# A change to a kernel

A Trainium2 kernel in Tile for eight cores. Each change is traced through the code before it is run; then its result is given, and at the end why.

## The inputs

From the reference program:

~~~python
kernel_name = 'mk_macaron_d1_jaxref_r8_043eac'
_drawn_inputs = setup_float32
def setup_float32(seed: int=0):
    np.random.seed(seed)
    _w = jnp.asarray
    def _L0_attn_setup():
        import jax, jax.numpy as jnp
        import numpy as np
        from jax import lax
        N_EMBD = 128
        N_HEAD = 16
        HEAD_DIM = N_EMBD // N_HEAD
        EPS = 1e-06
        B, T = (4, 256)
        def _feature_map(x):
            return jax.nn.elu(x) + 1.0
        key = jax.random.key(0)
        ks = jax.random.split(key, 5)
        scale = 1.0 / np.sqrt(N_EMBD)
        return {'x': jax.random.normal(ks[0], (B, T, N_EMBD), jnp.float32), 'W_attn': jax.random.normal(ks[1], (N_EMBD, 3 * N_EMBD), jnp.float32) * scale, 'b_attn': jax.random.normal(ks[2], (3 * N_EMBD,), jnp.float32) * 0.01, 'W_proj': jax.random.normal(ks[3], (N_EMBD, N_EMBD), jnp.float32) * scale, 'b_proj': jax.random.normal(ks[4], (N_EMBD,), jnp.float32) * 0.01}
    _L0_attn_in = _L0_attn_setup()
    def _L0_ffn_setup():
        import jax, jax.numpy as jnp
        import numpy as np
        B, S = (4, 64)
        H = 128
        I = 352
        E = 8
        K = 2
        IS = 176
        key = jax.random.key(0)
        ks = jax.random.split(key, 8)
        def init(k, shape, fan_in):
            return (jax.random.normal(k, shape, jnp.float32) / np.sqrt(fan_in)).astype(jnp.float32)
        return {'hidden_states': jax.random.normal(ks[0], (B, S, H), jnp.float32), 'gate_w': init(ks[1], (H, E), H), 'Wg': init(ks[2], (E, H, I), H), 'Wu': init(ks[3], (E, H, I), H), 'Wd': init(ks[4], (E, I, H), I), 'Sg': init(ks[5], (H, IS), H), 'Su': init(ks[6], (H, IS), H), 'Sd': init(ks[7], (IS, H), IS)}
    _L0_ffn_in = _L0_ffn_setup()
    _d = {'L0_attn_x': _L0_attn_in['x'], 'L0_attn_W_attn': _L0_attn_in['W_attn'], 'L0_attn_b_attn': _L0_attn_in['b_attn'], 'L0_attn_W_proj': _L0_attn_in['W_proj'], 'L0_attn_b_proj': _L0_attn_in['b_proj'], 'L0_ffn_gate_w': _L0_ffn_in['gate_w'], 'L0_ffn_Wg': _L0_ffn_in['Wg'], 'L0_ffn_Wu': _L0_ffn_in['Wu'], 'L0_ffn_Wd': _L0_ffn_in['Wd'], 'L0_ffn_Sg': _L0_ffn_in['Sg'], 'L0_ffn_Su': _L0_ffn_in['Su'], 'L0_ffn_Sd': _L0_ffn_in['Sd']}
    _x0 = _d['L0_attn_x']
    _d['L0_attn_x'] = jax.random.normal(jax.random.fold_in(jax.random.key(0), 1), (32, 256, 128), dtype=_x0.dtype)
    del _x0
    return _d
def setup_float32(seed=0):
    import zlib
    import numpy as np
    out = dict(_drawn_inputs(seed))
    spreads = {}
    factors = {'L0_attn_b_attn': 3.526, 'L0_attn_b_proj': 3.795}
    for name, (base, spread) in spreads.items():
        noise = np.random.default_rng([zlib.crc32(name.encode()), seed]).standard_normal(out[name].shape)
        drawn = base * np.exp(spread * noise) if base else spread * noise
        out[name] = jnp.asarray(drawn.astype(out[name].dtype))
    for name, factor in factors.items():
        out[name] = (out[name] * factor).astype(out[name].dtype)
    return out
def setup_inputs():
    return {k: jnp.asarray(v).astype(jnp.bfloat16) for k, v in setup_float32(0).items()}
~~~

## The kernel

This version passes the check below.

~~~python
from concourse import bass, mybir
F32 = mybir.dt.float32
BF = mybir.dt.bfloat16
ALU = mybir.AluOpType
ACT = mybir.ActivationFunctionType
AX = mybir.AxisListType
def input_shard_spec():
    return {"L0_attn_x": (("core_a", "core_b", "hbm"), None, None)}
def kernel(tc, ins, outs):
    nc = tc.nc
    out = outs[0]
    x_d = ins["L0_attn_x"]
    E, H, I = ins["L0_ffn_Wg"].shape
    IS = ins["L0_ffn_Sg"].shape[1]
    NTOK = x_d.shape[0] * x_d.shape[1]
    NT = NTOK // 128
    NB = NT // 2
    EI = E * I
    TOT = EI + IS
    NI = (TOT + 127) // 128
    NR = EI // 128
    PAD = NI * 128
    NS = NI // 2
    NH, HD = 16, 8
    from contextlib import ExitStack
    with ExitStack() as es:
        cst = es.enter_context(tc.tile_pool(name="cst", bufs=1))
        wk = es.enter_context(tc.tile_pool(name="wk", bufs=2))
        xp = es.enter_context(tc.tile_pool(name="xp", bufs=3))
        hp = es.enter_context(tc.tile_pool(name="hp", bufs=6))
        sgp = es.enter_context(tc.tile_pool(name="sgp", bufs=14))
        pg = es.enter_context(tc.tile_pool(name="pg", bufs=2, space=bass.MemoryType.PSUM))
        pu = es.enter_context(tc.tile_pool(name="pu", bufs=2, space=bass.MemoryType.PSUM))
        po = es.enter_context(tc.tile_pool(name="po", bufs=1, space=bass.MemoryType.PSUM))
        pm = es.enter_context(tc.tile_pool(name="pm", bufs=3, space=bass.MemoryType.PSUM))
        dr = es.enter_context(tc.tile_pool(name="dr", bufs=3, space=bass.MemoryType.DRAM))
        xb = cst.tile([128, NT, 128], BF, name="xb")
        xf = x_d[:, :, :].flatten_outer_dims().rearrange("(t p) h -> p t h", p=128)
        Wg = cst.tile([128, PAD], BF, name="Wg")
        Wu = cst.tile([128, PAD], BF, name="Wu")
        Wd = cst.tile([128, NI, 128], BF, name="Wd")
        gw = cst.tile([128, E], BF, name="gw")
        Wa = cst.tile([128, 3 * H], BF, name="Wa")
        Wp = cst.tile([128, H], BF, name="Wp")
        ba = cst.tile([128, 3 * H], BF, name="ba")
        bp = cst.tile([128, H], BF, name="bp")
        nc.sync.dma_start(out=xb[:, 0:2, :], in_=xf[:, 0:2, :])
        nc.scalar.dma_start(out=gw[:], in_=ins["L0_ffn_gate_w"][:, :])
        nc.sync.dma_start(out=xb[:, 2:NT, :], in_=xf[:, 2:NT, :])
        nc.scalar.dma_start(out=Wg[:, 0:EI].rearrange("h (e i) -> h e i", e=E),
                            in_=ins["L0_ffn_Wg"][:, :, :].rearrange("e h i -> h e i"))
        nc.sync.dma_start(out=Wu[:, 0:EI].rearrange("h (e i) -> h e i", e=E),
                          in_=ins["L0_ffn_Wu"][:, :, :].rearrange("e h i -> h e i"))
        nc.sync.dma_start(out=Wg[:, EI:TOT], in_=ins["L0_ffn_Sg"][:, :])
        nc.sync.dma_start(out=Wu[:, EI:TOT], in_=ins["L0_ffn_Su"][:, :])
        ident = cst.tile([128, 128], BF, name="ident")
        nc.gpsimd.memset(ident[:], 1.0)
        nc.gpsimd.affine_select(out=ident[:], in_=ident[:], pattern=[[-1, 128]], compare_op=ALU.is_equal,
                                fill=0.0, base=0, channel_multiplier=1)
        mhalf = cst.tile([128, 8], F32, name="mhalf")
        nc.gpsimd.memset(mhalf[:], -0.5)
        jmat = cst.tile([128, 128], BF, name="jmat")
        nc.vector.memset(jmat[:], 1.0 / 128)
        warm = cst.tile([128, 1], F32, name="warm")
        nc.scalar.activation(out=warm[:], in_=mhalf[:, 0:1], func=ACT.Silu)
        NCP = 3
        ccp = [cst.tile([128, 2, 128], BF, name=f"ccp{k}") for k in range(NCP)]
        for k in range(NCP):
            nc.vector.memset(ccp[k][:], 0.0)
        pgw = pm.tile([128, E], F32, name="pgw", tag="m")
        nc.tensor.matmul(pgw[:], jmat[:], gw[:], start=True, stop=True)
        gc = cst.tile([128, E], F32, name="gc")
        nc.vector.tensor_sub(out=gc[:], in0=gw[:], in1=pgw[:])
        gch = cst.tile([128, E], BF, name="gch")
        nc.vector.tensor_copy(out=gch[:], in_=gc[:])
        gcl = cst.tile([128, E], BF, name="gcl")
        nc.vector.tensor_sub(out=gcl[:], in0=gc[:], in1=gch[:])
        cross = {}
        for t in range(NR):
            e0, e1 = (128 * t) // I, (128 * t + 127) // I
            if e0 != e1:
                cross[t] = (e0, e1, e1 * I - 128 * t)
        cidx = {t: k for k, t in enumerate(cross)}
        Wx = cst.tile([128, max(1, len(cross)), 2, 128], BF, name="Wx")
        bd = cst.tile([128, NH], F32, name="bd")
        jm = cst.tile([128, 4], F32, name="jm")
        tri = cst.tile([128, 128], BF, name="tri")
        ones = cst.tile([128, 256], BF, name="ones")
        mone = cst.tile([128, 1], F32, name="mone")
        def late_setup():
            nc.vector.memset(Wx[:], 0.0)
            nc.vector.memset(Wg[:, TOT:PAD], 0.0)
            nc.vector.memset(Wu[:, TOT:PAD], 0.0)
            nc.vector.memset(Wd[:, NI - 1, :], 0.0)
            nc.vector.memset(ba[:], 0.0)
            nc.vector.memset(ba[32:33, 0:2 * H], 1.0)
            nc.vector.memset(bp[:], 0.0)
            nc.vector.memset(ones[:], 1.0)
            nc.vector.memset(mone[:], -1.0)
            nc.scalar.dma_start(out=Wd[:, 0:NR, :],
                                in_=ins["L0_ffn_Wd"][:, :, :].flatten_outer_dims().rearrange("(t p) h -> p t h", p=128))
            nc.sync.dma_start(out=Wd[:, NR, :], in_=ins["L0_ffn_Sd"][0:128, :])
            nc.sync.dma_start(out=Wd[0:IS - 128, NR + 1, :], in_=ins["L0_ffn_Sd"][128:IS, :])
            yield
            for k, (t, (e0, e1, sp)) in enumerate(cross.items()):
                nc.gpsimd.tensor_copy(out=Wx[:, k, 0, 0:sp], in_=Wu[:, 128 * t:128 * t + sp])
                nc.gpsimd.tensor_copy(out=Wx[:, k, 1, sp:128], in_=Wu[:, 128 * t + sp:128 * t + 128])
            yield
            nc.sync.dma_start(out=Wa[:], in_=ins["L0_attn_W_attn"][:, :])
            nc.sync.dma_start(out=Wp[:], in_=ins["L0_attn_W_proj"][:, :])
            nc.sync.dma_start(out=ba[0:1, :], in_=ins["L0_attn_b_attn"][:].rearrange("(o f) -> o f", o=1))
            nc.sync.dma_start(out=bp[0:1, :], in_=ins["L0_attn_b_proj"][:].rearrange("(o f) -> o f", o=1))
            nc.gpsimd.memset(tri[:], 1.0)
            nc.gpsimd.affine_select(out=tri[:], in_=tri[:], pattern=[[1, 128]], compare_op=ALU.is_ge,
                                    fill=0.0, base=0, channel_multiplier=-1)
            yield
            nc.gpsimd.memset(bd[:], 1.0)
            nc.gpsimd.affine_select(out=bd[:], in_=bd[:], pattern=[[-HD, NH]], compare_op=ALU.is_ge,
                                    fill=0.0, base=0, channel_multiplier=1)
            nc.gpsimd.affine_select(out=bd[:], in_=bd[:], pattern=[[HD, NH]], compare_op=ALU.is_ge,
                                    fill=0.0, base=HD - 1, channel_multiplier=-1)
            nc.vector.tensor_reduce(out=jm[:], in_=bd[:].rearrange("p (g j) -> p j g", j=4), op=ALU.add, axis=AX.X)
        X0 = [xb[:, 2 * b:2 * b + 2, :] for b in range(NB)]
        X1 = [cst.tile([128, 2, 128], F32, name=f"x1_{b}") for b in range(NB)]
        X2 = [cst.tile([128, 2, 128], F32, name=f"x2_{b}") for b in range(NB)]
        def stats(src):
            st = wk.tile([128, 2, 6], F32, name="st")
            mv = wk.tile([128, 2, 2], F32, name="mv")
            for i in range(2):
                nc.vector.bn_stats(out=st[:, i, :], in_=src[:, i, :])
            for i in range(2):
                nc.vector.bn_aggr(out=mv[:, i, :], in_=st[:, i, :])
            rs = wk.tile([128, 2], F32, name="rs")
            ve = wk.tile([128, 2], F32, name="ve")
            nc.vector.tensor_scalar_add(out=ve[:], in0=mv[:, :, 1], scalar1=1e-5)
            nc.gpsimd.tensor_tensor(out=rs[:], in0=ve[:], in1=mhalf[:, 0:2], op=ALU.pow)
            return mv, rs
        def apply_ln(eng, dst, src, mv, rs):
            for i in range(2):
                eng.tensor_scalar(out=dst[:, i, :], in0=src[:, i, :], scalar1=mv[:, i, 0:1],
                                  scalar2=rs[:, i:i + 1], op0=ALU.subtract, op1=ALU.mult)
        st_all = {}
        def stats_x(b0, b1):
            n = 2 * (b1 - b0)
            st = cst.tile([128, n, 6], F32, name=f"stx{b0}")
            mv = cst.tile([128, n, 2], F32, name=f"mvx{b0}")
            ve = cst.tile([128, n], F32, name=f"vex{b0}")
            rs = cst.tile([128, n], F32, name=f"rsx{b0}")
            for i in range(n):
                nc.vector.bn_stats(out=st[:, i, :], in_=xb[:, 2 * b0 + i, :])
            for i in range(n):
                nc.vector.bn_aggr(out=mv[:, i, :], in_=st[:, i, :])
            nc.vector.tensor_scalar_add(out=ve[:], in0=mv[:, :, 1], scalar1=1e-5)
            nc.gpsimd.tensor_tensor(out=rs[:], in0=ve[:], in1=mhalf[:, 0:n], op=ALU.pow)
            for b in range(b0, b1):
                k = 2 * (b - b0)
                st_all[b] = (mv[:, k:k + 2, :], rs[:, k:k + 2])
        npre = [0]
        def prep(src, raw, res, first=False, xst=None):
            mv, rs = stats(src) if xst is None else st_all[xst]
            yield
            hi = wk.tile([128, 2, 128], BF, name="hi")
            xT = xp.tile([128, 2, 256], BF, name="xT")
            if raw:
                pt = pm.tile([128, 2, 256], BF, name="pt", tag="m")
                for i in range(2):
                    nc.tensor.transpose(pt[:, 1, 128 * i:128 * i + 128], src[:, i, :], ident[:])
                apply_ln(nc.vector, hi, src, mv, rs)
                yield
                for i in range(2):
                    nc.tensor.transpose(pt[:, 0, 128 * i:128 * i + 128], hi[:, i, :], ident[:])
                nc.scalar.copy(out=xT[:], in_=pt[:])
                res["xT"] = xT
                yield
                pl = pm.tile([128, 2, E], F32, name="pl", tag="m")
                for i in range(2):
                    xs = xT[:, 1, 128 * i:128 * i + 128]
                    nc.tensor.matmul(pl[:, i, :], xs, gch[:], start=True, stop=False)
                    nc.tensor.matmul(pl[:, i, :], xs, gcl[:], start=False, stop=True)
            else:
                xn = wk.tile([128, 2, 128], F32, name="xn")
                apply_ln(nc.vector, xn, src, mv, rs)
                yield
                nc.gpsimd.tensor_copy(out=hi[:], in_=xn[:])
                lo = wk.tile([128, 2, 128], BF, name="lo")
                nc.gpsimd.tensor_sub(out=lo[:], in0=xn[:], in1=hi[:])
                yield
                pt = pm.tile([128, 2, 256], BF, name="pt", tag="m")
                for i in range(2):
                    nc.tensor.transpose(pt[:, 0, 128 * i:128 * i + 128], hi[:, i, :], ident[:])
                for i in range(2):
                    nc.tensor.transpose(pt[:, 1, 128 * i:128 * i + 128], lo[:, i, :], ident[:])
                nc.scalar.copy(out=xT[:], in_=pt[:])
                res["xT"] = xT
                yield
                pl = pm.tile([128, 2, E], F32, name="pl", tag="m")
                for i in range(2):
                    nc.tensor.matmul(pl[:, i, :], xT[:, 0, 128 * i:128 * i + 128], gw[:], start=True, stop=False)
                    nc.tensor.matmul(pl[:, i, :], xT[:, 1, 128 * i:128 * i + 128], gw[:], start=False, stop=True)
            mx = wk.tile([128, 2, 8], F32, name="mx")
            for i in range(2):
                nc.vector.max(out=mx[:, i, :], in_=pl[:, i, :])
            sm = wk.tile([128, 2, 1], F32, name="sm")
            nc.vector.tensor_add(out=sm[:], in0=mx[:, :, 0:1], in1=mx[:, :, 1:2])
            z = wk.tile([128, 2, E], F32, name="z")
            nc.vector.scalar_tensor_tensor(out=z[:], in0=sm[:].to_broadcast([128, 2, E]), scalar=-0.5, in1=pl[:],
                                           op0=ALU.mult, op1=ALU.add)
            mk = wk.tile([128, 2, E], F32, name="mk")
            nc.vector.tensor_tensor(out=mk[:], in0=pl[:], in1=mx[:, :, 1:2].to_broadcast([128, 2, E]), op=ALU.is_ge)
            th = wk.tile([128, 2, E], F32, name="th")
            if raw:
                for i in range(2):
                    nc.scalar.activation(out=th[:, i, :], in_=z[:, i, :], func=ACT.Tanh, scale=rs[:, i:i + 1])
            else:
                nc.scalar.activation(out=th[:], in_=z[:], func=ACT.Tanh)
            yield
            cc = ccp[npre[0] % NCP]
            npre[0] += 1
            nc.vector.scalar_tensor_tensor(out=cc[:, :, 0:E], in0=th[:], scalar=1.0, in1=mk[:], op0=ALU.add,
                                           op1=ALU.mult)
            yield
            pc = pm.tile([128, 256], BF, name="pc", tag="m")
            for i in range(2):
                nc.tensor.transpose(pc[:, 128 * i:128 * i + 128], cc[:, i, :], ident[:])
            cT = wk.tile([E, 256], BF, name="cT")
            nc.scalar.mul(out=cT[:], in_=pc[0:E, :], mul=0.5)
            cd = dr.tile([E, 256], BF, name="cd")
            nc.sync.dma_start(out=cd[:], in_=cT[:])
            cb = wk.tile([128, E, 256], BF, name="cb")
            nc.sync.dma_start(out=cb[:], in_=cd[:].partition_broadcast(128))
            yield
            xc = xp.tile([128, E, 256], BF, name="xc")
            res["xc"] = xc
            for e in range(E):
                eng = nc.gpsimd
                if first and e in (0, 1, 3, 5, 6):
                    eng = nc.vector
                eng.tensor_tensor(out=xc[:, e, :], in0=cb[:, e, :], in1=xT[:, 0, :], op=ALU.mult)
                if e % 2 == 1:
                    yield
        def attn(src, dst):
            mv, rs = stats(src)
            yield
            hi = wk.tile([128, 2, 128], BF, name="hia")
            apply_ln(nc.vector, hi, src, mv, rs)
            v1 = wk.tile([128, 2, NH, HD + 1], BF, name="v1")
            nc.gpsimd.memset(v1[:, :, :, HD:HD + 1], 1.0)
            yield
            pt = pm.tile([128, 256], BF, name="pta", tag="m")
            for i in range(2):
                nc.tensor.transpose(pt[:, 128 * i:128 * i + 128], hi[:, i, :], ident[:])
            xT = wk.tile([128, 256], BF, name="xTa")
            nc.scalar.copy(out=xT[:], in_=pt[:])
            yield
            pqk = pm.tile([128, 2, 256], F32, name="pqk", tag="m")
            for c in range(2):
                nc.tensor.matmul(pqk[:, c, :], Wa[:, 128 * c:128 * c + 128], xT[:], start=True, stop=False)
                nc.tensor.matmul(pqk[:, c, :], ba[:, 128 * c:128 * c + 128], ones[:], start=False, stop=True)
            ex = wk.tile([128, 2, 256], F32, name="ex")
            nc.scalar.activation(out=ex[:], in_=pqk[:], func=ACT.Exp, bias=mone[:])
            yield
            pv = pm.tile([128, 2, 128], F32, name="pv", tag="m")
            for i in range(2):
                nc.tensor.matmul(pv[:, i, :], xT[:, 128 * i:128 * i + 128], Wa[:, 256:384], start=True, stop=False)
                nc.tensor.matmul(pv[:, i, :], ones[:, 0:128], ba[:, 256:384], start=False, stop=True)
            phi = wk.tile([128, 2, 256], BF, name="phi")
            nc.vector.scalar_tensor_tensor(out=phi[:], in0=ex[:], scalar=1.0, in1=pqk[:], op0=ALU.min, op1=ALU.max)
            nc.scalar.copy(out=v1[:, :, :, 0:HD], in_=pv[:].rearrange("p i (h d) -> p i h d", h=NH))
            yield
            qm = wk.tile([128, 4, 256], BF, name="qm")
            for j in range(4):
                nc.vector.tensor_scalar_mul(out=qm[:, j, :], in0=phi[:, 0, :], scalar1=jm[:, j:j + 1])
            pk = pm.tile([128, 128], BF, name="pk", tag="m")
            nc.tensor.transpose(pk[:], phi[:, 1, 0:128], ident[:])
            kt = wk.tile([128, 128], BF, name="kt")
            nc.scalar.copy(out=kt[:], in_=pk[:])
            yield
            yb = wk.tile([128, 2, 128], BF, name="yb")
            kv = wk.tile([128, NH, HD + 1], BF, name="kv")
            def norm(py, i):
                dn = wk.tile([128, NH, 1], F32, name="dn")
                nc.vector.tensor_scalar_add(out=dn[:], in0=py[:, :, HD:HD + 1], scalar1=1e-6)
                rd = wk.tile([128, NH, 1], F32, name="rd")
                nc.vector.reciprocal(out=rd[:], in_=dn[:])
                nc.vector.tensor_tensor(out=yb[:, i, :].rearrange("p (h d) -> p h d", h=NH), in0=py[:, :, 0:HD],
                                        in1=rd[:].to_broadcast([128, NH, HD]), op=ALU.mult)
            for i in range(2):
                S = wk.tile([128, NH, 128], BF, name="S")
                for q0 in (0, 2):
                    pss = []
                    for q in (q0, q0 + 1):
                        ps = pm.tile([128, 4, 128], F32, name="ps", tag="m")
                        nc.tensor.matmul(ps[:], phi[32 * q:32 * q + 32, 1, 128 * i:128 * i + 128],
                                         qm[32 * q:32 * q + 32, :, 128 * i:128 * i + 128], start=True, stop=True)
                        pss.append(ps)
                    for q, ps in zip((q0, q0 + 1), pss):
                        sl = S[:, 4 * q:4 * q + 4, :]
                        if q % 2 == 0:
                            nc.vector.tensor_tensor(out=sl, in0=ps[:],
                                                    in1=tri[:].rearrange("p (o t) -> p o t", o=1).to_broadcast([128, 4, 128]),
                                                    op=ALU.mult)
                        else:
                            nc.scalar.copy(out=sl, in_=ps[:])
                            nc.gpsimd.affine_select(out=sl, in_=sl, pattern=[[0, 4], [1, 128]], compare_op=ALU.is_ge,
                                                    fill=0.0, base=0, channel_multiplier=-1)
                    yield
                    if i == 0 and q0 == 0:
                        pkv = pm.tile([128, NH, HD + 1], F32, name="pkv", tag="m")
                        nc.tensor.matmul(pkv[:], kt[:], v1[:, 0, :, :], start=True, stop=True)
                        nc.vector.tensor_tensor(out=kv[:], in0=pkv[:],
                                                in1=bd[:].rearrange("p (h o) -> p h o", o=1).to_broadcast([128, NH, HD + 1]),
                                                op=ALU.mult)
                        yield
                yield
                py = pm.tile([128, NH, HD + 1], F32, name="py", tag="m")
                for h in range(NH):
                    nc.tensor.matmul(py[:, h, :], S[:, h, :], v1[:, i, h, :], start=(h == 0), stop=(i == 0 and h == NH - 1),
                                     skip_group_check=True)
                if i == 1:
                    nc.tensor.matmul(py[:], phi[:, 0, 128:256], kv[:], start=False, stop=True, skip_group_check=True)
                norm(py, i)
                yield
            pyT = pm.tile([128, 256], BF, name="pyT", tag="m")
            for i in range(2):
                nc.tensor.transpose(pyT[:, 128 * i:128 * i + 128], yb[:, i, :], ident[:])
            yT = wk.tile([128, 256], BF, name="yT")
            nc.scalar.copy(out=yT[:], in_=pyT[:])
            yield
            pp = pm.tile([128, 2, 128], F32, name="pp", tag="m")
            for i in range(2):
                nc.tensor.matmul(pp[:, i, :], yT[:, 128 * i:128 * i + 128], Wp[:], start=True, stop=False)
                nc.tensor.matmul(pp[:, i, :], ones[:, 0:128], bp[:], start=False, stop=True)
            nc.vector.tensor_add(out=dst, in0=pp[:], in1=src)
        ob = [cst.tile([128, 2, 128], BF, name=f"ob{b}") for b in range(NB)]
        every = [cst.tile([128, 8, 2, 128], BF, name=f"ev{b}") for b in range(NB)]
        of = out[:, :, :].flatten_outer_dims().rearrange("(r t p) h -> p r t h", r=8, p=128)
        R1 = [{} for _ in range(NB)]
        R2 = [{} for _ in range(NB)]
        with tc.collective(replica_groups=[list(range(8))], shared_outs=[e[:] for e in every], sems=NB) as cc_:
            def send(b):
                cc_.remote_dma_broadcast_einops(every[b][:], ob[b][:], remote_sem=cc_.sems[b],
                                                repeat="R p t f -> S p R t f")
                cc_.wait_inc(cc_.sems[b], 16, acquire=[every[b][:]])
                for i in range(2):
                    nc.sync.dma_start(out=of[:, :, 2 * b + i, :], in_=every[b][:, :, i, :])
            slots = [(lay, b) for lay in (1, 2) for b in range(NB)]
            late = late_setup()
            jobs = [
                [late, 2, 2, 6],
                [prep(X0[1], True, R1[1], xst=1), 10, 0, 9],
                [prep(X0[2], True, R1[2], xst=2), 10, 8, 20],
                [prep(X0[3], True, R1[3], xst=3), 10, 20, 32],
                [attn(X1[0][:], X2[0][:]), 16, 15, 33],
                [prep(X2[0][:], False, R2[0]), 11, 34, 45],
                [attn(X1[1][:], X2[1][:]), 16, 27, 45],
                [prep(X2[1][:], False, R2[1]), 11, 46, 57],
                [attn(X1[2][:], X2[2][:]), 16, 39, 57],
                [prep(X2[2][:], False, R2[2]), 11, 58, 69],
                [attn(X1[3][:], X2[3][:]), 16, 51, 69],
                [prep(X2[3][:], False, R2[3]), 11, 70, 81],
            ]
            done = [0] * len(jobs)
            def side(s, upto=None):
                for k, (gen, n, s0, s1) in enumerate(jobs):
                    if s < s0:
                        continue
                    want = n if s >= s1 else (n * (s - s0 + 1)) // (s1 - s0 + 1)
                    while done[k] < want:
                        done[k] += 1
                        next(gen, None)
                    if s == s1:
                        for _ in gen:
                            pass
            stats_x(0, 1)
            for k, _ in enumerate(prep(X0[0], True, R1[0], first=True, xst=0)):
                if k in (2, 4):
                    next(late)
                if k == 2:
                    stats_x(1, NB)
            NSTEP = NS * len(slots)
            LAG = 2
            pend = []
            acc = [None]
            def down(job):
                s, hh = job
                slot, p = divmod(s, NS)
                lay, b = slots[slot]
                if p == 0:
                    acc[0] = po.tile([128, 2, 128], F32, name="acc")
                a = acc[0]
                for j in range(2):
                    t = 2 * p + j
                    for i in range(2):
                        nc.tensor.matmul(a[:, i, :], hh[:, j, 128 * i:128 * i + 128], Wd[:, t, :],
                                         start=(t == 0 and i == 0), stop=(t == NI - 1 and i == 1),
                                         skip_group_check=True)
                if p == NS - 1:
                    src, dst = (X0[b], X1[b][:]) if lay == 1 else (X2[b][:], ob[b][:])
                    nc.vector.scalar_tensor_tensor(out=dst, in0=a[:], scalar=0.5, in1=src, op0=ALU.mult, op1=ALU.add)
                    if lay == 2:
                        send(b)
            for s in range(NSTEP + LAG):
                if s < NSTEP:
                    slot, p = divmod(s, NS)
                    lay, b = slots[slot]
                    r = (R1 if lay == 1 else R2)[b]
                    xT, xc = r["xT"], r["xc"]
                    g = pg.tile([128, 2, 256], F32, name="g")
                    u = pu.tile([128, 2, 256], F32, name="u")
                    for j in range(2):
                        t = 2 * p + j
                        nc.tensor.matmul(g[:, j, :], Wg[:, 128 * t:128 * t + 128], xT[:, 0, :], start=True, stop=True)
                    sg = sgp.tile([128, 2, 256], BF, name="sg")
                    nc.scalar.activation(out=sg[:], in_=g[:], func=ACT.Silu)
                    for j in range(2):
                        t = 2 * p + j
                        if t in cross:
                            e0, e1, sp = cross[t]
                            nc.tensor.matmul(u[:, j, :], Wx[:, cidx[t], 0, :], xc[:, e0, :], start=True, stop=False)
                            nc.tensor.matmul(u[:, j, :], Wx[:, cidx[t], 1, :], xc[:, e1, :], start=False, stop=True)
                        else:
                            rhs = xT[:, 0, :] if t >= NR else xc[:, (128 * t) // I, :]
                            nc.tensor.matmul(u[:, j, :], Wu[:, 128 * t:128 * t + 128], rhs, start=True, stop=True)
                    hh = hp.tile([128, 2, 256], BF, name="hh")
                    nc.vector.tensor_tensor(out=hh[:], in0=u[:], in1=sg[:], op=ALU.mult)
                    pend.append((s, hh))
                    side(s)
                if s >= LAG:
                    down(pend.pop(0))
~~~

## The check

Each version is built for the chip and then run in the instruction-level simulator with its race detector on. The run must end, and the outputs must be finite and agree with the reference within bounds. A version can fail by a data race, a semaphore race, a deadlock, NaN or inf, wrong values, a read of memory that it has not written, or a refusal by the build. The simulator fills memory that was never written with NaN and refuses most reads of bytes that still belong to an earlier tile. Tile gives a tile its slot at its first write; tiles of one tag take their slots in the order in which the code first writes them, while other ready work may be reordered; a deadlock over slots is found when the kernel is built. The race detector takes semaphore waits and drains, with what follows from them, as order. Queue order serves between TensorE's matmuls and transposes, except in the row-tile case below; on another engine it does not order a compute instruction's write after an earlier compute instruction's read, whatever the distance. It also counts as data races, when nothing orders them, two engines on one PSUM bank and 32-partition quadrant, reads included; two matmuls from different row tiles of one tiling mode into one bank and quadrant; and two Pool instructions in which different Q7 cores both read or both write the same 16 partitions, the cores being counted from each operand's start partition. A wait on an engine's compute instruction covers its earlier compute instructions. Most reads of SBUF or PSUM bytes last written under another tensor's name are refused, padding included.

## Change 1, to the kernel above

~~~diff
--- before.py
+++ after.py
@@ -59,6 +59,8 @@
                                 fill=0.0, base=0, channel_multiplier=1)
         mhalf = cst.tile([128, 8], F32, name="mhalf")
         nc.gpsimd.memset(mhalf[:], -0.5)
+        identf = cst.tile([128, 128], F32, name="identf")
+        nc.vector.tensor_copy(out=identf[:], in_=ident[:])
         jmat = cst.tile([128, 128], BF, name="jmat")
         nc.vector.memset(jmat[:], 1.0 / 128)
         warm = cst.tile([128, 1], F32, name="warm")
@@ -101,11 +103,11 @@
                                 in_=ins["L0_ffn_Wd"][:, :, :].flatten_outer_dims().rearrange("(t p) h -> p t h", p=128))
             nc.sync.dma_start(out=Wd[:, NR, :], in_=ins["L0_ffn_Sd"][0:128, :])
             nc.sync.dma_start(out=Wd[0:IS - 128, NR + 1, :], in_=ins["L0_ffn_Sd"][128:IS, :])
-            yield
+            yield 2
             for k, (t, (e0, e1, sp)) in enumerate(cross.items()):
                 nc.gpsimd.tensor_copy(out=Wx[:, k, 0, 0:sp], in_=Wu[:, 128 * t:128 * t + sp])
                 nc.gpsimd.tensor_copy(out=Wx[:, k, 1, sp:128], in_=Wu[:, 128 * t + sp:128 * t + 128])
-            yield
+            yield 2
             nc.sync.dma_start(out=Wa[:], in_=ins["L0_attn_W_attn"][:, :])
             nc.sync.dma_start(out=Wp[:], in_=ins["L0_attn_W_proj"][:, :])
             nc.sync.dma_start(out=ba[0:1, :], in_=ins["L0_attn_b_attn"][:].rearrange("(o f) -> o f", o=1))
@@ -113,7 +115,7 @@
             nc.gpsimd.memset(tri[:], 1.0)
             nc.gpsimd.affine_select(out=tri[:], in_=tri[:], pattern=[[1, 128]], compare_op=ALU.is_ge,
                                     fill=0.0, base=0, channel_multiplier=-1)
-            yield
+            yield 2
             nc.gpsimd.memset(bd[:], 1.0)
             nc.gpsimd.affine_select(out=bd[:], in_=bd[:], pattern=[[-HD, NH]], compare_op=ALU.is_ge,
                                     fill=0.0, base=0, channel_multiplier=1)
@@ -157,46 +159,39 @@
                 st_all[b] = (mv[:, k:k + 2, :], rs[:, k:k + 2])
         npre = [0]
         def prep(src, raw, res, first=False, xst=None):
-            mv, rs = stats(src) if xst is None else st_all[xst]
-            yield
+            xT = xp.tile([128, 256], BF, name="xT")
+            res["xT"] = xT
             hi = wk.tile([128, 2, 128], BF, name="hi")
-            xT = xp.tile([128, 2, 256], BF, name="xT")
             if raw:
+                mv, rs = st_all[xst]
                 pt = pm.tile([128, 2, 256], BF, name="pt", tag="m")
+                xr = wk.tile([128, 256], BF, name="xr")
                 for i in range(2):
                     nc.tensor.transpose(pt[:, 1, 128 * i:128 * i + 128], src[:, i, :], ident[:])
+                nc.scalar.copy(out=xr[:], in_=pt[:, 1, :])
                 apply_ln(nc.vector, hi, src, mv, rs)
-                yield
+                yield 1
                 for i in range(2):
                     nc.tensor.transpose(pt[:, 0, 128 * i:128 * i + 128], hi[:, i, :], ident[:])
-                nc.scalar.copy(out=xT[:], in_=pt[:])
-                res["xT"] = xT
-                yield
+                nc.scalar.copy(out=xT[:], in_=pt[:, 0, :])
                 pl = pm.tile([128, 2, E], F32, name="pl", tag="m")
                 for i in range(2):
-                    xs = xT[:, 1, 128 * i:128 * i + 128]
+                    xs = xr[:, 128 * i:128 * i + 128]
                     nc.tensor.matmul(pl[:, i, :], xs, gch[:], start=True, stop=False)
                     nc.tensor.matmul(pl[:, i, :], xs, gcl[:], start=False, stop=True)
+                yield 1
             else:
-                xn = wk.tile([128, 2, 128], F32, name="xn")
-                apply_ln(nc.vector, xn, src, mv, rs)
-                yield
-                nc.gpsimd.tensor_copy(out=hi[:], in_=xn[:])
-                lo = wk.tile([128, 2, 128], BF, name="lo")
-                nc.gpsimd.tensor_sub(out=lo[:], in0=xn[:], in1=hi[:])
-                yield
-                pt = pm.tile([128, 2, 256], BF, name="pt", tag="m")
-                for i in range(2):
-                    nc.tensor.transpose(pt[:, 0, 128 * i:128 * i + 128], hi[:, i, :], ident[:])
-                for i in range(2):
-                    nc.tensor.transpose(pt[:, 1, 128 * i:128 * i + 128], lo[:, i, :], ident[:])
-                nc.scalar.copy(out=xT[:], in_=pt[:])
-                res["xT"] = xT
-                yield
+                pt = pm.tile([128, 256], F32, name="ptf", tag="m")
+                for i in range(2):
+                    nc.tensor.transpose(pt[:, 128 * i:128 * i + 128], src[:, i, :], identf[:])
+                xr = wk.tile([128, 256], F32, name="xrf")
+                nc.scalar.copy(out=xr[:], in_=pt[:])
+                mv, rs = stats(src)
+                yield 1
                 pl = pm.tile([128, 2, E], F32, name="pl", tag="m")
                 for i in range(2):
-                    nc.tensor.matmul(pl[:, i, :], xT[:, 0, 128 * i:128 * i + 128], gw[:], start=True, stop=False)
-                    nc.tensor.matmul(pl[:, i, :], xT[:, 1, 128 * i:128 * i + 128], gw[:], start=False, stop=True)
+                    nc.tensor.matmul(pl[:, i, :], xr[:, 128 * i:128 * i + 128], gc[:], start=True, stop=True)
+                yield 1
             mx = wk.tile([128, 2, 8], F32, name="mx")
             for i in range(2):
                 nc.vector.max(out=mx[:, i, :], in_=pl[:, i, :])
@@ -207,18 +202,23 @@
                                            op0=ALU.mult, op1=ALU.add)
             mk = wk.tile([128, 2, E], F32, name="mk")
             nc.vector.tensor_tensor(out=mk[:], in0=pl[:], in1=mx[:, :, 1:2].to_broadcast([128, 2, E]), op=ALU.is_ge)
+            yield 1
             th = wk.tile([128, 2, E], F32, name="th")
-            if raw:
-                for i in range(2):
-                    nc.scalar.activation(out=th[:, i, :], in_=z[:, i, :], func=ACT.Tanh, scale=rs[:, i:i + 1])
-            else:
-                nc.scalar.activation(out=th[:], in_=z[:], func=ACT.Tanh)
-            yield
+            for i in range(2):
+                nc.scalar.activation(out=th[:, i, :], in_=z[:, i, :], func=ACT.Tanh, scale=rs[:, i:i + 1])
+            if not raw:
+                apply_ln(nc.vector, hi, src, mv, rs)
+            yield 1
             cc = ccp[npre[0] % NCP]
             npre[0] += 1
             nc.vector.scalar_tensor_tensor(out=cc[:, :, 0:E], in0=th[:], scalar=1.0, in1=mk[:], op0=ALU.add,
                                            op1=ALU.mult)
-            yield
+            if not raw:
+                pt2 = pm.tile([128, 256], BF, name="pt2", tag="m")
+                for i in range(2):
+                    nc.tensor.transpose(pt2[:, 128 * i:128 * i + 128], hi[:, i, :], ident[:])
+                nc.scalar.copy(out=xT[:], in_=pt2[:])
+            yield 1
             pc = pm.tile([128, 256], BF, name="pc", tag="m")
             for i in range(2):
                 nc.tensor.transpose(pc[:, 128 * i:128 * i + 128], cc[:, i, :], ident[:])
@@ -228,55 +228,88 @@
             nc.sync.dma_start(out=cd[:], in_=cT[:])
             cb = wk.tile([128, E, 256], BF, name="cb")
             nc.sync.dma_start(out=cb[:], in_=cd[:].partition_broadcast(128))
-            yield
+            yield 5
             xc = xp.tile([128, E, 256], BF, name="xc")
             res["xc"] = xc
             for e in range(E):
                 eng = nc.gpsimd
                 if first and e in (0, 1, 3, 5, 6):
                     eng = nc.vector
-                eng.tensor_tensor(out=xc[:, e, :], in0=cb[:, e, :], in1=xT[:, 0, :], op=ALU.mult)
-                if e % 2 == 1:
-                    yield
+                eng.tensor_tensor(out=xc[:, e, :], in0=cb[:, e, :], in1=xT[:], op=ALU.mult)
+                yield 1
         def attn(src, dst):
             mv, rs = stats(src)
-            yield
+            v1 = wk.tile([128, 2, NH, HD + 1], BF, name="v1")
+            nc.gpsimd.memset(v1[:, :, :, HD:HD + 1], 1.0)
+            yield 2
             hi = wk.tile([128, 2, 128], BF, name="hia")
             apply_ln(nc.vector, hi, src, mv, rs)
-            v1 = wk.tile([128, 2, NH, HD + 1], BF, name="v1")
-            nc.gpsimd.memset(v1[:, :, :, HD:HD + 1], 1.0)
-            yield
+            yield 1
             pt = pm.tile([128, 256], BF, name="pta", tag="m")
             for i in range(2):
                 nc.tensor.transpose(pt[:, 128 * i:128 * i + 128], hi[:, i, :], ident[:])
             xT = wk.tile([128, 256], BF, name="xTa")
             nc.scalar.copy(out=xT[:], in_=pt[:])
-            yield
+            yield 1
             pqk = pm.tile([128, 2, 256], F32, name="pqk", tag="m")
             for c in range(2):
                 nc.tensor.matmul(pqk[:, c, :], Wa[:, 128 * c:128 * c + 128], xT[:], start=True, stop=False)
                 nc.tensor.matmul(pqk[:, c, :], ba[:, 128 * c:128 * c + 128], ones[:], start=False, stop=True)
             ex = wk.tile([128, 2, 256], F32, name="ex")
             nc.scalar.activation(out=ex[:], in_=pqk[:], func=ACT.Exp, bias=mone[:])
-            yield
+            yield 1
             pv = pm.tile([128, 2, 128], F32, name="pv", tag="m")
             for i in range(2):
                 nc.tensor.matmul(pv[:, i, :], xT[:, 128 * i:128 * i + 128], Wa[:, 256:384], start=True, stop=False)
                 nc.tensor.matmul(pv[:, i, :], ones[:, 0:128], ba[:, 256:384], start=False, stop=True)
+            nc.scalar.copy(out=v1[:, :, :, 0:HD], in_=pv[:].rearrange("p i (h d) -> p i h d", h=NH))
+            yield 2
             phi = wk.tile([128, 2, 256], BF, name="phi")
             nc.vector.scalar_tensor_tensor(out=phi[:], in0=ex[:], scalar=1.0, in1=pqk[:], op0=ALU.min, op1=ALU.max)
-            nc.scalar.copy(out=v1[:, :, :, 0:HD], in_=pv[:].rearrange("p i (h d) -> p i h d", h=NH))
-            yield
+            yield 1
             qm = wk.tile([128, 4, 256], BF, name="qm")
-            for j in range(4):
+            for j in range(2):
                 nc.vector.tensor_scalar_mul(out=qm[:, j, :], in0=phi[:, 0, :], scalar1=jm[:, j:j + 1])
             pk = pm.tile([128, 128], BF, name="pk", tag="m")
             nc.tensor.transpose(pk[:], phi[:, 1, 0:128], ident[:])
             kt = wk.tile([128, 128], BF, name="kt")
             nc.scalar.copy(out=kt[:], in_=pk[:])
-            yield
+            yield 1
+            for j in range(2, 4):
+                nc.vector.tensor_scalar_mul(out=qm[:, j, :], in0=phi[:, 0, :], scalar1=jm[:, j:j + 1])
+            pkv = pm.tile([128, NH, HD + 1], F32, name="pkv", tag="m")
+            nc.tensor.matmul(pkv[:], kt[:], v1[:, 0, :, :], start=True, stop=True)
+            kv = wk.tile([128, NH, HD + 1], BF, name="kv")
+            nc.vector.tensor_tensor(out=kv[:], in0=pkv[:],
+                                    in1=bd[:].rearrange("p (h o) -> p h o", o=1).to_broadcast([128, NH, HD + 1]),
+                                    op=ALU.mult)
+            yield 1
             yb = wk.tile([128, 2, 128], BF, name="yb")
-            kv = wk.tile([128, NH, HD + 1], BF, name="kv")
+            def scores(S, i, q0):
+                pss = []
+                for q in (q0, q0 + 1):
+                    ps = pm.tile([128, 4, 128], F32, name="ps", tag="m")
+                    nc.tensor.matmul(ps[:], phi[32 * q:32 * q + 32, 1, 128 * i:128 * i + 128],
+                                     qm[32 * q:32 * q + 32, :, 128 * i:128 * i + 128], start=True, stop=True)
+                    pss.append(ps)
+                for q, ps in zip((q0, q0 + 1), pss):
+                    sl = S[:, 4 * q:4 * q + 4, :]
+                    if q % 2 == 0:
+                        nc.vector.tensor_tensor(out=sl, in0=ps[:],
+                                                in1=tri[:].rearrange("p (o t) -> p o t", o=1).to_broadcast([128, 4, 128]),
+                                                op=ALU.mult)
+                    else:
+                        nc.scalar.copy(out=sl, in_=ps[:])
+                        nc.gpsimd.affine_select(out=sl, in_=sl, pattern=[[0, 4], [1, 128]], compare_op=ALU.is_ge,
+                                                fill=0.0, base=0, channel_multiplier=-1)
+            def mm2(S, i):
+                py = pm.tile([128, NH, HD + 1], F32, name="py", tag="m")
+                for h in range(NH):
+                    nc.tensor.matmul(py[:, h, :], S[:, h, :], v1[:, i, h, :], start=(h == 0), stop=(i == 0 and h == NH - 1),
+                                     skip_group_check=True)
+                if i == 1:
+                    nc.tensor.matmul(py[:], phi[:, 0, 128:256], kv[:], start=False, stop=True, skip_group_check=True)
+                return py
             def norm(py, i):
                 dn = wk.tile([128, NH, 1], F32, name="dn")
                 nc.vector.tensor_scalar_add(out=dn[:], in0=py[:, :, HD:HD + 1], scalar1=1e-6)
@@ -284,48 +317,28 @@
                 nc.vector.reciprocal(out=rd[:], in_=dn[:])
                 nc.vector.tensor_tensor(out=yb[:, i, :].rearrange("p (h d) -> p h d", h=NH), in0=py[:, :, 0:HD],
                                         in1=rd[:].to_broadcast([128, NH, HD]), op=ALU.mult)
-            for i in range(2):
-                S = wk.tile([128, NH, 128], BF, name="S")
-                for q0 in (0, 2):
-                    pss = []
-                    for q in (q0, q0 + 1):
-                        ps = pm.tile([128, 4, 128], F32, name="ps", tag="m")
-                        nc.tensor.matmul(ps[:], phi[32 * q:32 * q + 32, 1, 128 * i:128 * i + 128],
-                                         qm[32 * q:32 * q + 32, :, 128 * i:128 * i + 128], start=True, stop=True)
-                        pss.append(ps)
-                    for q, ps in zip((q0, q0 + 1), pss):
-                        sl = S[:, 4 * q:4 * q + 4, :]
-                        if q % 2 == 0:
-                            nc.vector.tensor_tensor(out=sl, in0=ps[:],
-                                                    in1=tri[:].rearrange("p (o t) -> p o t", o=1).to_broadcast([128, 4, 128]),
-                                                    op=ALU.mult)
-                        else:
-                            nc.scalar.copy(out=sl, in_=ps[:])
-                            nc.gpsimd.affine_select(out=sl, in_=sl, pattern=[[0, 4], [1, 128]], compare_op=ALU.is_ge,
-                                                    fill=0.0, base=0, channel_multiplier=-1)
-                    yield
-                    if i == 0 and q0 == 0:
-                        pkv = pm.tile([128, NH, HD + 1], F32, name="pkv", tag="m")
-                        nc.tensor.matmul(pkv[:], kt[:], v1[:, 0, :, :], start=True, stop=True)
-                        nc.vector.tensor_tensor(out=kv[:], in0=pkv[:],
-                                                in1=bd[:].rearrange("p (h o) -> p h o", o=1).to_broadcast([128, NH, HD + 1]),
-                                                op=ALU.mult)
-                        yield
-                yield
-                py = pm.tile([128, NH, HD + 1], F32, name="py", tag="m")
-                for h in range(NH):
-                    nc.tensor.matmul(py[:, h, :], S[:, h, :], v1[:, i, h, :], start=(h == 0), stop=(i == 0 and h == NH - 1),
-                                     skip_group_check=True)
-                if i == 1:
-                    nc.tensor.matmul(py[:], phi[:, 0, 128:256], kv[:], start=False, stop=True, skip_group_check=True)
-                norm(py, i)
-                yield
+            S0 = wk.tile([128, NH, 128], BF, name="S")
+            S1 = wk.tile([128, NH, 128], BF, name="S")
+            scores(S0, 0, 0)
+            yield 1
+            scores(S0, 0, 2)
+            yield 1
+            scores(S1, 1, 0)
+            yield 1
+            py0 = mm2(S0, 0)
+            norm(py0, 0)
+            yield 1
+            scores(S1, 1, 2)
+            yield 2
+            py1 = mm2(S1, 1)
+            norm(py1, 1)
+            yield 2
             pyT = pm.tile([128, 256], BF, name="pyT", tag="m")
             for i in range(2):
                 nc.tensor.transpose(pyT[:, 128 * i:128 * i + 128], yb[:, i, :], ident[:])
             yT = wk.tile([128, 256], BF, name="yT")
             nc.scalar.copy(out=yT[:], in_=pyT[:])
-            yield
+            yield 1
             pp = pm.tile([128, 2, 128], F32, name="pp", tag="m")
             for i in range(2):
                 nc.tensor.matmul(pp[:, i, :], yT[:, 128 * i:128 * i + 128], Wp[:], start=True, stop=False)
@@ -340,49 +353,68 @@
             def send(b):
                 cc_.remote_dma_broadcast_einops(every[b][:], ob[b][:], remote_sem=cc_.sems[b],
                                                 repeat="R p t f -> S p R t f")
+            def store(b):
                 cc_.wait_inc(cc_.sems[b], 16, acquire=[every[b][:]])
                 for i in range(2):
                     nc.sync.dma_start(out=of[:, :, 2 * b + i, :], in_=every[b][:, :, i, :])
             slots = [(lay, b) for lay in (1, 2) for b in range(NB)]
-            late = late_setup()
-            jobs = [
-                [late, 2, 2, 6],
-                [prep(X0[1], True, R1[1], xst=1), 10, 0, 9],
-                [prep(X0[2], True, R1[2], xst=2), 10, 8, 20],
-                [prep(X0[3], True, R1[3], xst=3), 10, 20, 32],
-                [attn(X1[0][:], X2[0][:]), 16, 15, 33],
-                [prep(X2[0][:], False, R2[0]), 11, 34, 45],
-                [attn(X1[1][:], X2[1][:]), 16, 27, 45],
-                [prep(X2[1][:], False, R2[1]), 11, 46, 57],
-                [attn(X1[2][:], X2[2][:]), 16, 39, 57],
-                [prep(X2[2][:], False, R2[2]), 11, 58, 69],
-                [attn(X1[3][:], X2[3][:]), 16, 51, 69],
-                [prep(X2[3][:], False, R2[3]), 11, 70, 81],
-            ]
-            done = [0] * len(jobs)
-            def side(s, upto=None):
-                for k, (gen, n, s0, s1) in enumerate(jobs):
-                    if s < s0:
-                        continue
-                    want = n if s >= s1 else (n * (s - s0 + 1)) // (s1 - s0 + 1)
-                    while done[k] < want:
-                        done[k] += 1
-                        next(gen, None)
-                    if s == s1:
-                        for _ in gen:
-                            pass
-            stats_x(0, 1)
-            for k, _ in enumerate(prep(X0[0], True, R1[0], first=True, xst=0)):
-                if k in (2, 4):
-                    next(late)
-                if k == 2:
-                    stats_x(1, NB)
             NSTEP = NS * len(slots)
             LAG = 2
-            pend = []
+            late = late_setup()
+            jobs = [[2, late], [0, prep(X0[1], True, R1[1], xst=1)], [8, prep(X0[2], True, R1[2], xst=2)],
+                    [20, prep(X0[3], True, R1[3], xst=3)]]
+            for b in range(NB):
+                def chain(b=b):
+                    yield from attn(X1[b][:], X2[b][:])
+                    yield 1
+                    yield from prep(X2[b][:], False, R2[b])
+                jobs.append([NS * (b + 1) + LAG + 1, chain()])
+            def side(s):
+                for job in jobs:
+                    while job[0] is not None and job[0] <= s:
+                        w = next(job[1], None)
+                        job[0] = None if w is None else job[0] + w
+                if s == 80:
+                    store(0)
+                    store(1)
+                if s == 90:
+                    store(2)
             acc = [None]
-            def down(job):
-                s, hh = job
+            SG = {}
+            HH = {}
+            def gate(s):
+                slot, p = divmod(s, NS)
+                lay, b = slots[slot]
+                xT = (R1 if lay == 1 else R2)[b]["xT"]
+                g = pg.tile([128, 2, 256], F32, name="g")
+                for j in range(2):
+                    t = 2 * p + j
+                    nc.tensor.matmul(g[:, j, :], Wg[:, 128 * t:128 * t + 128], xT[:], start=True, stop=True)
+                sg = sgp.tile([128, 2, 256], BF, name="sg")
+                nc.scalar.activation(out=sg[:], in_=g[:], func=ACT.Silu)
+                SG[s] = sg
+            def up(s):
+                slot, p = divmod(s, NS)
+                lay, b = slots[slot]
+                r = (R1 if lay == 1 else R2)[b]
+                xT, xc = r["xT"], r["xc"]
+                u = pu.tile([128, 2, 256], F32, name="u")
+                for j in range(2):
+                    t = 2 * p + j
+                    if t in cross:
+                        e0, e1, sp = cross[t]
+                        nc.tensor.matmul(u[:, j, :], Wx[:, cidx[t], 0, :], xc[:, e0, :], start=True, stop=False)
+                        nc.tensor.matmul(u[:, j, :], Wx[:, cidx[t], 1, :], xc[:, e1, :], start=False, stop=True)
+                    else:
+                        rhs = xT[:] if t >= NR else xc[:, (128 * t) // I, :]
+                        nc.tensor.matmul(u[:, j, :], Wu[:, 128 * t:128 * t + 128], rhs, start=True, stop=True)
+                return u
+            def mul(s, u):
+                hh = hp.tile([128, 2, 256], BF, name="hh")
+                nc.vector.tensor_tensor(out=hh[:], in0=u[:], in1=SG.pop(s)[:], op=ALU.mult)
+                HH[s] = hh
+            def down(s):
+                hh = HH.pop(s)
                 slot, p = divmod(s, NS)
                 lay, b = slots[slot]
                 if p == 0:
@@ -399,31 +431,29 @@
                     nc.vector.scalar_tensor_tensor(out=dst, in0=a[:], scalar=0.5, in1=src, op0=ALU.mult, op1=ALU.add)
                     if lay == 2:
                         send(b)
-            for s in range(NSTEP + LAG):
-                if s < NSTEP:
-                    slot, p = divmod(s, NS)
-                    lay, b = slots[slot]
-                    r = (R1 if lay == 1 else R2)[b]
-                    xT, xc = r["xT"], r["xc"]
-                    g = pg.tile([128, 2, 256], F32, name="g")
-                    u = pu.tile([128, 2, 256], F32, name="u")
-                    for j in range(2):
-                        t = 2 * p + j
-                        nc.tensor.matmul(g[:, j, :], Wg[:, 128 * t:128 * t + 128], xT[:, 0, :], start=True, stop=True)
-                    sg = sgp.tile([128, 2, 256], BF, name="sg")
-                    nc.scalar.activation(out=sg[:], in_=g[:], func=ACT.Silu)
-                    for j in range(2):
-                        t = 2 * p + j
-                        if t in cross:
-                            e0, e1, sp = cross[t]
-                            nc.tensor.matmul(u[:, j, :], Wx[:, cidx[t], 0, :], xc[:, e0, :], start=True, stop=False)
-                            nc.tensor.matmul(u[:, j, :], Wx[:, cidx[t], 1, :], xc[:, e1, :], start=False, stop=True)
-                        else:
-                            rhs = xT[:, 0, :] if t >= NR else xc[:, (128 * t) // I, :]
-                            nc.tensor.matmul(u[:, j, :], Wu[:, 128 * t:128 * t + 128], rhs, start=True, stop=True)
-                    hh = hp.tile([128, 2, 256], BF, name="hh")
-                    nc.vector.tensor_tensor(out=hh[:], in0=u[:], in1=sg[:], op=ALU.mult)
-                    pend.append((s, hh))
-                    side(s)
-                if s >= LAG:
-                    down(pend.pop(0))
+            ET = mybir.EngineType
+            with tc.manual_schedule(engines={ET.PE, ET.Activation, ET.DVE, ET.Pool, ET.SP}):
+                stats_x(0, 1)
+                gs = 0
+                first = prep(X0[0], True, R1[0], first=True, xst=0)
+                for k, w in enumerate(first):
+                    if k == 1:
+                        stats_x(1, NB)
+                        next(late)
+                    if k == 5:
+                        next(late)
+                        while gs < 10:
+                            gate(gs)
+                            gs += 1
+                for s in range(NSTEP + LAG):
+                    if s < NSTEP:
+                        lead = max(0, 10 - s // 4)
+                        while gs <= min(s + lead, NSTEP - 1):
+                            gate(gs)
+                            gs += 1
+                        u = up(s)
+                        side(s)
+                        mul(s, u)
+                    if s >= LAG:
+                        down(s - LAG)
+                store(NB - 1)
~~~

### Trace

1. Inventory by hunk.
 - `identf` F32 [128,128] in `cst`, cast from `ident`.
 - `late_setup` yields become step counts.
 - `prep`: `xT` shrinks to [128,256]; `res["xT"]` is set at the start; new tiles `xr`, `xrf`, `ptf`, `pt2`. The non-raw router uses F32 transposes of `src` and an F32 matmul against `gc`; Tanh takes `scale=rs` in both branches.
 - `attn`: reordered into timed pieces, with `S0`/`S1` both from tag `S` and `pkv` moved earlier.
 - `send` loses its wait and stores to `store`.
 - The driver splits into `gate`, `up`, `mul` and `down`, with job timers, all inside `tc.manual_schedule`.

2. Constants: E=8, I=352, EI=2816, TOT=2992, NI=24, NR=22, NS=12, NT=8, NB=4, NSTEP=96. The schedule is manual for five engines, so the question for each wait is whether its producer, or the releaser of its slot, comes earlier in the text.

3. Early `res["xT"]`: can a gate read `xT` before anything writes it? A raw prep started at s0 writes `xT` in its second piece, at s0+1.
 - Slot 0: pieces 1 and 2 run before k=5, where gates 0..9 are issued.
 - Slot 1 (s0=0) writes at side(1). `lead` is 10 at s=2, so gate(12) is issued at s=2, after side(1). At s=1 the limit is 11. This is tight by one step, but ordered.
 - Slot 2 writes at side(9); gate(24) is issued at s=18 (lead 6).
 - Slot 3 writes at side(21); gate(36) is issued at s=34 (lead 2).
 - Slot 4: the chain starts at 15. The attn pieces fall at 15, 17, 18, 19, 20, 22, 23, 24, 25, 26, 27, 28, 29, 31, 33, 34, and prep starts at 35. `nc.scalar.copy(out=xT[:], in_=pt2[:])` is in its fifth piece, s=39; gate(48) is issued at s=48, since lead is 0 from s=40.
 - Slot 7 is 36 later: written at 75, read from 84.

4. `xc`: is each expert plane written before `up` reads it? After `yield 5`, plane e is written at s0+10+e. For slot 1 that is side(10+e). up(12) uses e=0 (side 10). up(13) holds t=2, columns 256..383, which crosses into e=1 (side 11). up(14) holds t=5, needing e=2 (side 12). up(16) holds t=8, needing e=3 (side 13). Plane 7 is written at 17 and first read at t=19, s=21. For slot 4, plane e is written at 45+e and slot 4 begins at 48: e=1 at 46 before 49, e=7 at 52 before 57. `res["xc"]` exists at 10, before up(12). Chains 1 to 3 are the same shifted by 12.

5. `xp` has three slots per tag. The fourth `xT`, at s=21, needs slot 0's tile, last read at up(11). The fifth, at 39, needs the one last read at 23; the last, at 75, needs slot 4's, last read at 59. The fourth `xc`, at 30, follows up(11); the fifth, at 45, follows up(23). No writer precedes its releaser.

6. `sgp` has 14 buffers. At s=0 gates 0..10 are out before mul(0): 11 live, and the count never grows because lead falls. `pg` is released by the Silu in the same `gate`. `pu`: one `u` is pending across side(s), and two buffers exist. `hp`: three live of six. `po`: `acc` is rewritten at p=0, after the previous p=11 evacuation.

7. `pm`: three banks on tag `m`; can four tiles be live? Those crossing a yield are raw `pt` (s0 to s0+1), `pl` (one step) and `pqk` (19 to 22 in chain 0, since `phi` reads it at 22).
 - The densest place is s=20: `pqk` is live, job 3 writes `pt`, then chain 0 writes `pv`. That is exactly three; `pv` is drained by the copy into `v1` in the same piece.
 - At s=21 job 3 finishes `pt` with the `xT` copy before `pl` is written, so `pv`'s and `pt`'s banks are both free and `pqk` keeps its own.
 - A strict rotation would put `pl` on `pqk`'s bank. DVE would then meet job 3's `max` on `pl` before chain 0's `phi`, a cycle. The slot, however, comes from the free pool at first write, so a released bank serves.
 - At s=22 `pl` and `pqk` are read and released.
 - `scores` needs two banks: at s=25 job 3's `pc` is drained earlier in the text. At s=37 chain 0's `pl` is read before chain 1's `scores`, because `jobs` lists chain 0 first.
 - pqk of chain 1 lives 31..34 beside chain 0's `py`, `pyT` and `pp`, one at a time.

8. `wk` has two buffers. Stats tiles are made at 15, 27, 35, 39, 47, 51, 59, 71. prep 0's set (35) is used until 38 and overwritten by the set of 47. `v1` of chain 0 is read last at 31; the third is written at 39. `S0` and `S1` fill both `S` slots; chain 1 rewrites the first at 37, after mm2 at 28, and the second at 39, after mm2 at 31. `cb`: job 2's at 13 takes the first prep's slot, job 3's at 25 takes job 1's, read last at 17.

9. PSUM hazards. `xr` is copied from `pt[:,1,:]` by ScalarE while TensorE later writes `pt[:,0,...]` in the same bank. Both belong to one tile, whose same-bank engine pairs Tile serialises. The 32-row `scores` matmuls have a separate `ps` bank each.

10. Operands. F32 `src` against F32 `identf` into F32 `ptf` matches dtypes: the Trainium skill's PSUM page says transposes write the input dtype uncast. `xrf` and `gc` are both F32, and the group is one matmul with start and stop. `ptf` takes 1 KiB of a bank. DVE instructions still read at most one PSUM tensor. Pool operands start at partition 0.

11. Values. x·gc, with `gc = gw - mean(gw)`, equals (x−mean)·gw; positive `rs` keeps the top two, and Tanh applies it. `hi` for `xT` still uses `mv`, `rs`. `pkv` now follows `kt` and `v1`; all four `qm` planes precede `scores`. The late pieces: two before the loop, the third at s=2, `bd`/`jm` at s=4, before attn at 15. X1[0] is written by down(11) at s=13, before 15.

12. Stores. `send(0)` is issued at s=61, `send(1)` at 73, `send(2)` at 85, `send(3)` at 97. `store(0)` and `store(1)` come at 80, `store(2)` at 90, the last after the loop. The last `cb` DMA on the sync queue is at 76. Every core sends b before it waits on b, so no cross-core cycle forms. Each b keeps its own semaphore and one wait of 16.

13. Weighing. No fault is found. The riskiest new access is gate(12) reading slot 1's `xT` at s=2, closed by the copy into `xT` in job 1's second piece at side(1). The remaining doubt is bank assignment for `pl` at s=21 and the unseen behaviour of `manual_schedule`. The forecast is a pass.

Verdict before the run: it passes the check (chance of passing: 80 in 100).

### Result

The version passed the check.

## Why change 1 passed

A near version read memory that it had not written, or went out of bounds:

~~~text
concourse.bass_interp.WorkerFailure: Worker process crashed during simulation: 1 (exit code 1), 2 (exit code 1), 3 (exit code 1), 4 (exit code 1), 5 (exit code 1), 6 (exit code 1), 7 (exit code 1), 8 (exit code 1)
Worker 1 raised RuntimeError: Attempt to read data for sbuf tensor xT_354 (id: 79) accessed memory that's uninitialized
(The other workers' errors are in this exception's `raised`, and on stderr.)
~~~

From that version to this one:

~~~diff
--- before.py
+++ after.py
@@ -448,5 +448,5 @@
                 for s in range(NSTEP + LAG):
                     if s < NSTEP:
-                        lead = max(0, 11 - s // 4)
+                        lead = max(0, 10 - s // 4)
                         while gs <= min(s + lead, NSTEP - 1):
                             gate(gs)
~~~

The tightest place is the first gate of the second slot. `gate(12)` reads slot 1's `xT`, which `prep(X0[1], ...)` writes by `nc.scalar.copy(out=xT[:], in_=pt[:, 0, :])` in its second piece. That job starts at step 0 and each `yield 1` delays it one step, so the copy is issued in `side(1)`. In each loop trip the gates come before `side(s)`.

With `lead = max(0, 10 - s // 4)`, the limit at s=1 is gate 11 and at s=2 gate 12, so the copy precedes the read in the text.

With 11 the limit at s=1 is already 12, and `gate(12)` is issued before `side(1)`. No Python error results, because `res["xT"] = xT` ran in `side(0)`. The matmul reads a tile that nothing has yet written, and no earlier writer exists to wait for. The message, "sbuf tensor xT_354 ... uninitialized", names an `xT` tile but no reader; `gate(12)` is the likely one. With 11, slot 2 is first gated at s=17, after `side(9)`, and slot 3 at s=33, after `side(21)`, so only slot 1 breaks.

The rule that unwritten bytes may as a rule not be read comes from the check and the message; the order comes from the code.

On a chip. No chip run of this version is shown, and a pass in the simulator leaves that open.

The trace in hindsight. Step 3 decided the case: "gate(12) is issued at s=2, after side(1). At s=1 the limit is 11." The near version removes exactly that one step of margin, and step 13 named the same access as the riskiest.

Two doubts in step 13 rested on unseen builder behaviour: the bank that `pl` gets at s=21, and how `manual_schedule` treats the order. The pass settles both for this build: neither caused a deadlock or a refusal. It does not show which bank `pl` received. The count of 11 live `sg` tiles in step 6 also holds: gates 0 to 10 precede `mul(0)`, against 14 buffers.

To carry over. Where a manually ordered loop issues reads ahead of a generator that writes the tile piece by piece, work out the first step at which the lead reaches the next slot and compare it with the step of the writing piece, counting which comes first inside one trip.
